# A change to a kernel

A Trainium2 kernel in raw Bass. Each change is traced through the code before it is run; then its result is given, and at the end why.

## The inputs

From the reference program:

~~~python
kernel_name = 'mk_flamingo_gated_d2_seqx_r4_6a84ba'
~~~

The reference program's inputs, by name, type and shape:

~~~text
x: float32 [16, 128, 256]
ctx_1024: float32 [16, 128, 256]
mask_BxSxS2_ff1: float32 [16, 128, 128]
g_xattn: float32 [2]
g_ffn: float32 [2]
L0_xattn_igate_w: float32 [8, 768]
L0_xattn_igate_b: float32 [8]
L0_xattn_fgate_w: float32 [8, 768]
L0_xattn_fgate_b: float32 [8]
L0_xattn_ln_scale: float32 [256]
L0_ffn_router_w: float32 [8, 256]
L0_ffn_expert_bias: float32 [8]
L0_ffn_w1: float32 [8, 512, 256]
L0_ffn_w3: float32 [8, 512, 256]
L0_ffn_w2: float32 [8, 256, 512]
L0_ffn_sw1: float32 [2, 512, 256]
L0_ffn_sw3: float32 [2, 512, 256]
L0_ffn_sw2: float32 [2, 256, 512]
L1_xattn_Wq: float32 [256, 256]
L1_xattn_bq: float32 [256]
L1_xattn_Wk: float32 [256, 256]
L1_xattn_bk: float32 [256]
L1_xattn_Wv: float32 [256, 256]
L1_xattn_bv: float32 [256]
L1_ffn_router_w: float32 [16, 256]
L1_ffn_correction_bias: float32 [16]
L1_ffn_gate_w: float32 [16, 256, 64]
L1_ffn_up_w: float32 [16, 256, 64]
L1_ffn_down_w: float32 [16, 64, 256]
L1_ffn_shared_gate_w: float32 [512, 256]
L1_ffn_shared_up_w: float32 [512, 256]
L1_ffn_shared_down_w: float32 [256, 512]
~~~

## The kernel

This version passes the check below. Parts that the changes do not touch are left out, as marked.

~~~python
from contextlib import ExitStack
import math
import numpy as np
import concourse.bass as bass
from concourse import mybir
F32 = mybir.dt.float32
F32R = mybir.dt.float32r
U32 = mybir.dt.uint32
I32 = mybir.dt.int32
ALU = mybir.AluOpType
ACT = mybir.ActivationFunctionType
AX = mybir.AxisListType
ds = bass.ds
B, S, D = 16, 128, 256
KT = D // 128
T = B * S
CH = 4
NCH = B // CH
NH0, DH0 = 8, 32
NH1, DH1 = 16, 16
HID = 512
HT = HID // 128
# ... lines 23 to 42 left out
def norm_transpose(nc, tag, X, XNT, cst, XN=None, halves=None, beside=None,
                   products=None):
    half = CH // 2
    with ExitStack() as ctx:
        sb = lambda n, s, d=F32: ctx.enter_context(nc.sbuf_tensor(tag + n, s, d))
        sem = lambda n: ctx.enter_context(nc.semaphore(tag + n))
# ... lines 49 to 53 left out
        xn = XN if XN is not None else sb("xn", [128, B, D])
# ... lines 55 to 60 left out
        if beside is not None:
# ... lines 62 to 68 left out
        def _(dve):
            def finish(c):
                dve.wait_ge(std_ready, c + 1)
                dve.reciprocal(rstd[:, c * CH:(c + 1) * CH], std[:, c * CH:(c + 1) * CH])
                dve.drain()
                dve.scalar_tensor_tensor(shift[:, c * CH:(c + 1) * CH], mean_var[:, c * CH:(c + 1) * CH, 0], -1.0,
                                         rstd[:, c * CH:(c + 1) * CH], ALU.mult, ALU.mult).then_inc(rstd_ready, 1)
                for s in range(c * CH, c * CH + half):
                    last = dve.tensor_scalar(xn[:, s, :], X[:, s, :], mean_var[:, s, 0:1], rstd[:, s:s + 1],
                                             ALU.subtract, ALU.mult)
# ... lines 79 to 85 left out
            for c in range(NCH + 1):
                if c < NCH:
                    for s in range(c * CH, (c + 1) * CH):
                        dve.bn_stats(stats[:, s, :], X[:, s, :])
                    dve.drain()
                    for s in range(c * CH, (c + 1) * CH):
# ... lines 92 to 95 left out
                if c >= 2 and halves is not None:
                    low_halves(c - 2)
            if halves is not None:
                low_halves(NCH - 1)
        @block.tensor
        def _(pe):
            if products is not None:
                products.before(pe)
            for c in range(NCH + 1):
                if c < NCH:
# ... lines 106 to 109 left out
                    for k in range(KT):
                        for j in range(CH):
                            last = pe.transpose(turned[c % 2][k][:, j * 128:(j + 1) * 128],
                                                xn[:, c * CH + j, k * 128:(k + 1) * 128], cst[:, C_ID:C_ID + 128])
                    last.then_inc(turned_ready, 1)
                if c >= 1 and products is not None:
# ... lines 116 to 118 left out
        def _(act):
            def normalise(c):
                act.wait_ge(rstd_ready, c + 1)
                for s in range(c * CH + half, (c + 1) * CH):
                    last = act.activation(xn[:, s, :], X[:, s, :], ACT.Identity, bias=shift[:, s:s + 1],
                                          scale=rstd[:, s:s + 1])
                last.then_inc(xn_act, 1)
            def keep(c):
                act.wait_ge(turned_ready, c + 1)
                dst = XNT if halves is None else halves[0]
                for k in range(KT):
                    last = act.copy(dst[:, k, c * 512:(c + 1) * 512], turned[c % 2][k][:])
                last.then_inc(turned_free if halves is None else hi_ready, 1)
            for c in range(NCH + 2):
                if c < NCH:
                    act.wait_ge(var_ready, c + 1)
                    act.activation(std[:, c * CH:(c + 1) * CH], mean_var[:, c * CH:(c + 1) * CH, 1], ACT.Sqrt,
                                   bias=cst[:, C_EPS:C_EPS + 1]).then_inc(std_ready, 1)
                if 1 <= c <= NCH:
# ... lines 138 to 140 left out
class RouterLogits:
# ... lines 142 to 145 left out
    def chunk(self, pe, c):
        E = self.rw.shape[3]
        hi, lo = self.halves
        for s in range(c * CH, (c + 1) * CH):
            at = 2 * s * E
            for k in range(KT):
                tokens = slice(s * 128, (s + 1) * 128)
                pe.matmul(self.logits[:, at:at + 2 * E], hi[:, k, tokens], self.rw[:, :, k, :],
                          start=(s == 0 and k == 0), stop=False, skip_group_check=True)
                pe.matmul(self.logits[:, at:at + E], lo[:, k, tokens], self.rw[:, 0, k, :],
                          start=False, stop=(k == KT - 1), skip_group_check=True)
class GateProducts:
# ... lines 158 to 169 left out
    def products(self, pe, sequences, src, w, first, last):
        for s in sequences:
            for k in range(KT):
                pe.matmul(self.gate_ps[:, s * 16:(s + 1) * 16], src[:, k, s * 128:(s + 1) * 128], w[:, k, :],
                          start=(first and s == 0 and k == 0), stop=(last and k == KT - 1), skip_group_check=True)
# ... lines 175 to 177 left out
    def chunk(self, pe, c):
        self.products(pe, range(c * CH, (c + 1) * CH), self.XNT, self.wg, False, True)
def gates(nc, gate_ps, cst, bg, AT, ET, m_dram):
    with ExitStack() as ctx:
        sb = lambda n, s, d=F32: ctx.enter_context(nc.sbuf_tensor("g_" + n, s, d))
        sem = lambda n: ctx.enter_context(nc.semaphore("g_" + n))
# ... lines 184 to 209 left out
        def _(dve):
            dve.memset(ones[:], 1.0)
            dve.tensor_tensor(gate_tok[:].rearrange("p g s h -> p s g h"),
                              gate_ps[:, 0:256].rearrange("p (s g h) -> p s g h", s=B, g=2),
                              bg[:].rearrange("p (o g h) -> p o g h", o=1, g=2).broadcast_to([128, B, 2, NH0]),
# ... lines 215 to 219 left out
            dve.scalar_tensor_tensor(absf[:], fg, -1.0, fg, ALU.mult, ALU.max)
# ... lines 221 to 224 left out
            dve.tensor_tensor_scan(cs[:], ones[:], logf[:], 0.0, ALU.mult, ALU.add)
# ... lines 226 to 243 left out
def cell(nc, X, XNT, ctxT_all, ctx_dram, m_dram, cst, AT, ET, g_in, g_tanh, lns, ln_tanh,
         slots_blank):
    PAIRS = B // 2
    with ExitStack() as ctx:
        sb = lambda n, s, d=F32: ctx.enter_context(nc.sbuf_tensor("c_" + n, s, d))
        sem = lambda n: ctx.enter_context(nc.semaphore("c_" + n))
        two = lambda f, n, *a: [f(f"{n}{p}", *a) for p in range(2)]
        val = two(sb, "val", [128, CH, NH0, DH0])
# ... lines 252 to 257 left out
        h = sb("h", [128, B, D])
# ... lines 259 to 269 left out
        def wait(eng, counter, value):
            if value > 0:
                eng.wait_ge(counter, value)
        by_bank = lambda a: a.rearrange("p (r q k t) -> p r q k t", r=4, q=2, k=KT)
        @block.sync
        def _(sp):
            for i in range(PAIRS):
                wait(sp, expo_ready, i - 1)
                for q in range(2):
                    sp.dma_start(mrow[i % 2][:, q].rearrange("p k r t -> p (k r t)"),
                                 m_dram.rearrange("(b h) t -> b (h t)", b=B)[2 * i + q:2 * i + q + 1]
                                 .broadcast_to([128, NH0 * 128])).then_inc(m_loaded[i % 2], 16)
                if i < NCH:
                    wait(sp, v_ready, i - 1)
                    sp.dma_start(val[i % 2][:].rearrange("p s h d -> p s (h d)"),
                                 ctx_dram[i * CH:(i + 1) * CH].rearrange("s p d -> p s d")).then_inc(v_loaded[i % 2], 16)
            sp.wait_ge(slots_blank, 16)
        @block.gpsimd
        def _(pool):
            pool.memset(val1[:, :, :, DH0:DH0 + 1], 1.0)
            for c in range(NCH):
                pool.wait_ge(v_loaded[c % 2], 16 * (c // 2 + 1))
                pool.tensor_copy(val1[:, c * CH:(c + 1) * CH, :, 0:DH0].rearrange("p s h d -> p (s h) d"),
# ... lines 293 to 295 left out
        def _(pe):
            def scores(i):
                wait(pe, cmat_ready, i)
                for q in range(2):
                    tokens = slice((2 * i + q) * 128, (2 * i + q + 1) * 128)
                    for k in range(KT):
                        for r in range(4):
                            strip = slice(32 * r, 32 * r + 32)
                            at = r * 512 + (q * KT + k) * 128
                            last = pe.matmul(score[:, at:at + 128], ctxT_all[strip, k, tokens], XNT[strip, k, tokens],
                                             start=True, stop=True, skip_group_check=True)
                last.then_inc(score_ready, 1)
            def values(i):
                pe.wait_ge(cmat_ready, i + 1)
                pe.wait_ge(v_ready, 2 * i // CH + 1)
                wait(pe, h_ready, i - 1)
                for q in range(2):
                    for k in range(KT):
                        for r in range(4):
                            n = 4 * k + r
                            last = pe.matmul(pv[i % 2][:, q * 512 + n * 33:q * 512 + (n + 1) * 33], cmat[i % 2][:, q, k, r],
                                             val1[:, 2 * i + q, n], start=True, stop=True, skip_group_check=True)
# ... lines 318 to 339 left out
        def _(dve):
            def exponents(i):
                dve.wait_ge(m_loaded[i % 2], 32 * (i // 2 + 1))
                wait(dve, dmat_ready, i - 1)
                dve.tensor_tensor(expo[i % 2][:].rearrange("p q k r t -> p (q k r) t"),
                                  mrow[i % 2][:].rearrange("p q k r t -> p (q k r) t"),
                                  cst[:, C_PEN:C_PEN + 128].rearrange("p (o t) -> p o t", o=1).broadcast_to([128, 16, 128]),
                                  ALU.add).then_inc(expo_ready, 1)
            def weights(i):
# ... lines 349 to 351 left out
                for q in range(2):
                    last = dve.tensor_tensor(cmat[i % 2][:, q].rearrange("p k r t -> p r k t"),
                                             by_bank(score[:])[:, :, q],
                                             dmat[i % 2][:, q].rearrange("p k r t -> p r k t"), ALU.mult)
                last.then_inc(cmat_ready, 1)
            def finish(i):
# ... lines 358 to 367 left out
                for q in range(2):
                    last = dve.tensor_tensor(h[:, 2 * i + q, :].rearrange("p (h d) -> p h d", h=NH0), o[:, q, :, 0:DH0],
                                             rden[:, q].rearrange("p (h o) -> p h o", o=1).broadcast_to([128, NH0, DH0]),
                                             ALU.mult)
# ... lines 372 to 376 left out
            dve.tensor_scalar(ln_tanh[:], lns[:], g_tanh[:, 0:1], None, ALU.mult)
# ... lines 378 to 389 left out
            for s in range(B):
                dve.scalar_tensor_tensor(h[:, s, :], h[:, s, :], hmv[:, s, 0:1], ln_tanh[:], ALU.subtract, ALU.mult)
# ... lines 392 to 394 left out
            for s in range(B):
                dve.scalar_tensor_tensor(X[:, s, :], h[:, s, :], hrstd[:, s:s + 1], X[:, s, :], ALU.mult, ALU.add)
def attention(nc, X, XNT, ctxT_dram, mask_dram, w_dram, bq_dram, bv_dram, cst, tanh_col):
    HH = NH1 // 2
    with ExitStack() as ctx:
        sb = lambda n, s, d=F32: ctx.enter_context(nc.sbuf_tensor("a_" + n, s, d))
        sem = lambda n: ctx.enter_context(nc.semaphore("a_" + n))
        pb = lambda n: ctx.enter_context(nc.psum_tensor("a_" + n, [128, 512], F32))
        two = lambda f, n, *a: [f(f"{n}{p}", *a) for p in range(2)]
        w = sb("w", [128, 3, KT, D])
        bqk = sb("bqk", [128, 2, KT])
        bv = sb("bv", [128, D])
# ... lines 407 to 416 left out
        o_sb = sb("o_sb", [128, D])
        proj = pb("proj")
        score = [[pb(f"score{q}{k}") for k in range(2)] for q in range(2)]
        turned = two(pb, "turned")
        out_ps = pb("out_ps")
# ... lines 422 to 429 left out
        def wait(eng, counter, value):
            if not isinstance(value, int) or value > 0:
                eng.wait_ge(counter, value)
        def over(eng, body):
            body(0, 0)
            body(1, 1)
            with eng.Fori(0, (B - 4) // 2) as i:
# ... lines 437 to 440 left out
        tokens = lambda s: ds(s * 128, 128) if not isinstance(s, int) else slice(s * 128, (s + 1) * 128)
        bc = lambda a, n: a.rearrange("p (h o) -> p h o", o=1).broadcast_to([128, a.shape[1], n])
        rep = lambda a, n: a.rearrange("p (o t) -> p o t", o=1).broadcast_to([128, n, a.shape[1]])
        @block.sync
        def _(sp):
            sp.dma_start(w[:], w_dram.rearrange("w p k n -> p w k n")).then_inc(w_loaded, 16)
            sp.dma_start(bqk[:], bq_dram).then_inc(w_loaded, 16)
            sp.dma_start(bv[:], bv_dram.rearrange("(o n) -> o n", o=1).broadcast_to([128, D])).then_inc(w_loaded, 16)
            def load(s, p):
# ... lines 450 to 452 left out
                sp.dma_start(msk[p][:], mask_dram[ds(s, 1)].rearrange("o q k -> (o q) k")).then_inc(m_loaded[p], 16)
            over(sp, load)
        @block.tensor
        def _(pe):
# ... lines 457 to 498 left out
            def body(s, p, nth):
                first, end = isinstance(s, int) and s == 0, isinstance(s, int) and s == B - 1
# ... lines 501 to 503 left out
                if not first:
# ... lines 505 to 508 left out
                if not first:
# ... lines 510 to 514 left out
            with pe.Fori(0, (B - 4) // 2) as i:
# ... lines 516 to 522 left out
        def _(pool):
# ... lines 524 to 526 left out
            def prepare(s, p, nth):
                pool.wait_ge(m_loaded[p], nth * 16)
                wait(pool, score_free, 2 * s - 2)
                pool.tensor_tensor(msk1[p][:], msk[p][:], cst[:, C_ONE:C_ONE + 1].broadcast_to([128, 128]),
                                   ALU.subtract)
                pool.drain()
                pool.tensor_scalar(pen[p][:], msk1[p][:], 10000.0, None, ALU.mult).then_inc(pen_ready, 1)
                pool.wait_ge(qk_ready, s + 1)
                wait(pool, score_ready, 2 * s - 2)
                for q in range(KT):
                    pool.tensor_tensor(kbd[p][:, q], rep(kT[p][:, q], HH), bc(cst[:, C_BD1:C_BD1 + HH], 128),
                                       ALU.mult).then_inc(kbd_ready, 1)
# ... lines 539 to 544 left out
            with pool.Fori(0, (B - 2) // 2) as i:
# ... lines 546 to 586 left out
        def _(dve):
# ... lines 588 to 594 left out
            def soft(s, p, q):
# ... lines 596 to 600 left out
                for g in range(2):
                    last = dve.scalar_tensor_tensor(sc[p][q][:, 4 * g:4 * g + 4], rep(pen[p][:], 4), math.sqrt(DH1),
                                                    score[q][g][:].rearrange("p (h t) -> p h t", h=4),
                                                    ALU.mult, ALU.add)
                last.then_inc(score_free, 1)
                dve.drain()
                red = dve.tensor_reduce(mx[q][:], sc[p][q][:], AX.X, ALU.max)
# ... lines 608 to 612 left out
            def finish(s):
# ... lines 614 to 617 left out
                dve.tensor_scalar(rs2[:], rs[:], tanh_col, None, ALU.mult)
                dve.drain()
                dve.tensor_tensor(o_sb[:].rearrange("p (h d) -> p h d", h=NH1), o[:, :, 0:DH1], bc(rs2[:], DH1),
                                  ALU.mult).then_inc(out_free, 1)
                dve.drain()
                xs = X[:, ds(s, 1), :].rearrange("p o d -> p (o d)")
                dve.tensor_tensor(xs, xs, o_sb[:], ALU.add)
# ... lines 625 to 634 left out
def top1(dve, src, oh, mx, rev, shape):
    bc = lambda a: a.rearrange("p g (k o) -> p g k o", o=1).broadcast_to(shape)
    dve.tensor_reduce(mx, src, AX.X, ALU.max)
# ... lines 638 to 640 left out
    dve.tensor_tensor(oh, oh, rev, ALU.mult)
    dve.drain()
    dve.tensor_reduce(mx, oh, AX.X, ALU.max)
# ... lines 644 to 646 left out
def route0(nc, ps, bias_dram, cst, slots, slot_weight, tile_expert, tanh_col):
    with ExitStack() as ctx:
        sb = lambda n, s, d=F32: ctx.enter_context(nc.sbuf_tensor("r0_" + n, s, d))
        sem = lambda n: ctx.enter_context(nc.semaphore("r0_" + n))
# ... lines 651 to 664 left out
        def _(sp):
            sp.dma_start(eb[:], bias_dram.rearrange("(o n) -> o n", o=1).broadcast_to([128, E0])).then_inc(loaded, 16)
# ... lines 667 to 679 left out
        def _(dve):
            dve.wait_ge(loaded, 16)
            shape = [128, B, 1, E0]
            rev = cst[:, C_REV:C_REV + E0].rearrange("p (a b e) -> p a b e", a=1, b=1).broadcast_to(shape)
# ... lines 684 to 689 left out
            dve.tensor_tensor(lg[:], oh0[:],
                              eb[:].rearrange("p (a b e) -> p a b e", a=1, b=1).broadcast_to(shape), ALU.add)
            dve.drain()
            dve.tensor_reduce(m1[:], lg[:], AX.X, ALU.max)
            top1(dve, lg[:], oh0[:], scratch[:], rev, shape)
            dve.scalar_tensor_tensor(flat(l2), flat(oh0), -BIG, flat(lg), ALU.mult, ALU.add)
            dve.drain()
            dve.tensor_reduce(m2[:], l2[:], AX.X, ALU.max)
# ... lines 698 to 707 left out
            dve.tensor_scalar(slot_weight[:, :, 0:1], m2[:], tanh_col, None, ALU.mult)
            dve.drain()
            dve.tensor_tensor(slot_weight[:, :, 1:2], slot_weight[:, :, 0:1], e2[:], ALU.mult)
            dve.wait_ge(counts_ready, 1)
            cols = lambda a: a[:].rearrange("p e s -> p (e s)")
            dve.tensor_copy(cols(total), count_ps[:, 128:256])
            dve.drain()
            dve.tensor_tensor_scan(cols(running), cst[:, C_KEEP:C_KEEP + 128], cols(total), 0.0, ALU.mult, ALU.add)
            dve.drain()
            dve.tensor_tensor(over[:], running[:, :, B - 1:B].broadcast_to([128, E0, B]),
                              cst[:, C_STEP:C_STEP + B].rearrange("p (o j) -> p o j", o=1).broadcast_to([128, E0, B]),
                              ALU.is_gt)
            dve.drain()
            dve.tensor_reduce(ntile[:], over[:], AX.X, ALU.add)
            dve.drain()
            dve.tensor_tensor_scan(tile_end[:], cst[:, C_ONES:C_ONES + E0], ntile[:], 0.0, ALU.mult, ALU.add)
# ... lines 724 to 727 left out
            dve.scalar_tensor_tensor(running[:], base[:].rearrange("p (e o) -> p e o", o=1).broadcast_to([128, E0, B]),
                                     128.0, running[:], ALU.mult, ALU.add)
            dve.drain()
            dve.tensor_tensor(cols(pos), count_ps[:, 0:128], cols(running), ALU.add)
            dve.drain()
            for k, oh in enumerate((oh0, oh1)):
                dve.tensor_tensor(total[:].rearrange("p e s -> p s e") if k == 0 else over[:].rearrange("p e s -> p s e"),
                                  oh[:].rearrange("p s b e -> p s (b e)"), pos[:].rearrange("p e s -> p s e"), ALU.mult)
            dve.drain()
            for k, part in enumerate((total, over)):
                dve.tensor_reduce(slot_f[:, :, k:k + 1].rearrange("p s k -> p (s k)"), part[:].rearrange("p e s -> p s e"),
                                  AX.X, ALU.add)
            dve.tensor_tensor(ended[:], cst[0:1, C_TILE:C_TILE + NT].rearrange("p (i o) -> p i o", o=1)
                              .broadcast_to([1, NT, E0]),
                              tile_end[0:1, :].rearrange("p (o e) -> p o e", o=1).broadcast_to([1, NT, E0]), ALU.is_ge)
            dve.drain()
            dve.tensor_copy(slots[:], slot_f[:].rearrange("p s k -> p k s"))
            dve.tensor_reduce(expert_f[:], ended[:], AX.X, ALU.add)
# ... lines 746 to 749 left out
def routed_tiles(nc, W, w_dram, first_late, xg_dram, y_dram, tile_expert, cst):
    with ExitStack() as ctx:
        sb = lambda n, s, d=F32: ctx.enter_context(nc.sbuf_tensor("t_" + n, s, d))
        sem = lambda n: ctx.enter_context(nc.semaphore("t_" + n))
        pb = lambda n: ctx.enter_context(nc.psum_tensor("t_" + n, [128, 512], F32))
        two = lambda f, n, *a: [f(f"{n}{p}", *a) for p in range(2)]
        x = two(sb, "x", [128, D + 1])
        next_dest, dest = two(sb, "next_dest", [128, 1], I32), two(sb, "dest", [128, 1], I32)
        xT = two(sb, "xT", [128, KT, 128])
        act_g = two(sb, "act_g", [128, HID])
        hid = two(sb, "hid", [128, HID])
        hidT = two(sb, "hidT", [128, HT, 128])
        y = two(sb, "y", [128, D])
        gate, up, y_ps = two(pb, "gate"), two(pb, "up"), two(pb, "y_ps")
        x_turned, h_turned = pb("x_turned"), pb("h_turned")
# ... lines 765 to 767 left out
        silu_ready, hid_ready, ht_ready, hidT_ready = sem("silu_ready"), sem("hid_ready"), sem("ht_ready"), sem("hidT_ready")
# ... lines 769 to 771 left out
        def wait(eng, counter, value):
            if not isinstance(value, int) or value > 0:
                eng.wait_ge(counter, value)
        def over(eng, body):
# ... lines 776 to 778 left out
            with eng.Fori(0, pairs) as j:
# ... lines 780 to 785 left out
        def _(sp):
            def load(i, p, nth):
                wait(sp, xt_ready, i - 1)
                wait(sp, dest_ready, i - 1)
                sp.dma_start(x[p][:], xg_dram[ds(i * 128, 128), :]).then_inc(x_loaded[p], 16)
# ... lines 791 to 805 left out
        def _(pe):
# ... lines 807 to 813 left out
            def product(i, p, out, part, ready, e):
                if part == 0:
                    pe.wait_ge(xT_ready, i + 1)
                wait(pe, hid_ready, i - 1)
                for k in range(KT):
                    at = (part * KT + k) * HID
                    last = pe.matmul(out[p][:], xT[p][:, k], W[:, ds(e, 1), at:at + HID],
                                     start=(k == 0), stop=(k == KT - 1))
                last.then_inc(ready, 1)
            def turn_hidden(i, p):
                pe.wait_ge(hid_ready, i + 1)
                wait(pe, hidT_ready, i)
                for h in range(HT):
                    last = pe.transpose(h_turned[:, h * 128:(h + 1) * 128], hid[p][:, h * 128:(h + 1) * 128],
                                        cst[:, C_ID:C_ID + 128])
                last.then_inc(ht_ready, 1)
            def down(i, p, e):
                pe.wait_ge(hidT_ready, i + 1)
                wait(pe, y_ready, i - 1)
                for h in range(HT):
                    at = 2 * KT * HID + h * D
                    last = pe.matmul(y_ps[p][:, 0:D], hidT[p][:, h], W[:, ds(e, 1), at:at + D],
                                     start=(h == 0), stop=(h == HT - 1))
                last.then_inc(down_ready, 1)
            expert = lambda i: pe.value_load(tile_expert[0:1, ds(i, 1)], min_val=0, max_val=E0 - 1)
            def body(i, p, nth):
                e = expert(i)
                if inside(i, NT - 1):
                    e_next = expert(i + 1)
                    product(i + 1, 1 - p, gate, 0, gate_ready, e_next)
                turn_hidden(i, p)
                if inside(i, NT - 1):
                    product(i + 1, 1 - p, up, 1, up_ready, e_next)
# ... lines 847 to 852 left out
            product(0, 0, gate, 0, gate_ready, e0)
            product(0, 0, up, 1, up_ready, e0)
# ... lines 855 to 857 left out
        def _(act):
            def body(i, p, nth):
                act.wait_ge(gate_ready, i + 1)
                wait(act, hid_ready, i - 1)
                act.activation(act_g[p][:], gate[p][:], ACT.Silu).then_inc(silu_ready, 1)
# ... lines 863 to 867 left out
        def _(dve):
            def keep_x(i, p):
                dve.wait_ge(xt_ready, i + 1)
                wait(dve, up_ready, i - 1)
                dve.tensor_copy(xT[p][:].rearrange("p k t -> p (k t)"), x_turned[:, 0:D]).then_inc(xT_ready, 1)
                dve.tensor_copy(next_dest[p][:], x[p][:, D:D + 1].bitcast(I32)).then_inc(dest_ready, 1)
            def body(i, p, nth):
                dve.wait_ge(silu_ready, i + 1)
                dve.wait_ge(up_ready, i + 1)
                wait(dve, ht_ready, i - 1)
                dve.tensor_tensor(hid[p][:], act_g[p][:], up[p][:], ALU.mult).then_inc(hid_ready, 1)
# ... lines 879 to 884 left out
                dve.tensor_scalar(y[p][:], y_ps[p][:, 0:D], 1.0, None, ALU.mult)
# ... lines 886 to 890 left out
def combine(nc, X, y_dram, slot_weight):
    with ExitStack() as ctx:
        picked = ctx.enter_context(nc.sbuf_tensor("m_picked", [128, 2, B, D], F32))
        loaded = [[ctx.enter_context(nc.semaphore(f"m_loaded{c}{k}")) for k in range(2)] for c in range(NCH)]
        block = ctx.enter_context(nc.Block())
        @block.sync
        def _(sp):
            rows = y_dram[0:2 * T, :].rearrange("(k s p) d -> p k s d", k=2, s=B)
            for c in range(NCH):
                for k in range(2):
                    part = slice(c * CH, (c + 1) * CH)
                    sp.dma_start(picked[:, k, part, :], rows[:, k, part, :]).then_inc(loaded[c][k], 16)
        @block.vector
        def _(dve):
            for c in range(NCH):
                for k in range(2):
                    dve.wait_ge(loaded[c][k], 16)
                    for s in range(c * CH, (c + 1) * CH):
                        dve.scalar_tensor_tensor(X[:, s, :], picked[:, k, s, :], slot_weight[:, s, k:k + 1],
                                                 X[:, s, :], ALU.mult, ALU.add)
                    dve.drain()
def route1(nc, ps, beside, bias_dram, cst, comb_dram):
    with ExitStack() as ctx:
        sb = lambda n, s, d=F32: ctx.enter_context(nc.sbuf_tensor("r1_" + n, s, d))
        sem = lambda n: ctx.enter_context(nc.semaphore("r1_" + n))
# ... lines 916 to 929 left out
        def _(sp):
            sp.dma_start(eb[:], bias_dram.rearrange("(o n) -> o n", o=1).broadcast_to([128, E1])).then_inc(loaded, 16)
# ... lines 932 to 952 left out
        def _(dve):
# ... lines 954 to 963 left out
            rev = lambda n, sh: cst[:, C_REV:C_REV + n].rearrange("p (a b e) -> p a b e", a=1, b=1).broadcast_to(sh)
            dve.tensor_tensor(sbias[:], sg[:], eb[:].rearrange("p (o e) -> p o e", o=1).broadcast_to([128, B, E1]),
                              ALU.add)
            dve.drain()
            dve.tensor_reduce(g1[:], in_groups(sbias), AX.X, ALU.max)
            top1(dve, in_groups(sbias), in_groups(oh), gtmp[:], rev(EPG, gshape), gshape)
            dve.scalar_tensor_tensor(flat(cur), flat(oh), -BIG, flat(sbias), ALU.mult, ALU.add)
            dve.drain()
            dve.tensor_reduce(g2[:], in_groups(cur), AX.X, ALU.max)
# ... lines 973 to 976 left out
            dve.scalar_tensor_tensor(flat(gs), flat(gsel), -BIG, flat(gs), ALU.mult, ALU.add)
# ... lines 978 to 981 left out
            dve.tensor_scalar(gs[:], gsel[:], 1.0, BIG, ALU.subtract, ALU.mult)
            dve.drain()
            dve.tensor_tensor(in_groups(cur), in_groups(sbias),
                              gs[:].rearrange("p s (g o) -> p s g o", o=1).broadcast_to(gshape), ALU.add)
            dve.drain()
            for s in range(B):
                dve.max(largest[:, s, :], cur[:, s, :])
            dve.drain()
            dve.memset(largest[:, :, 4:8], -BIG)
            dve.drain()
            for s in range(B):
                dve.match_replace(oh[:, s, :], largest[:, s, :], cur[:, s, :], BIG)
            dve.drain()
            dve.scalar_tensor_tensor(in_groups(sel), in_groups(oh), BIG,
                                     gsel[:].rearrange("p s (g o) -> p s g o", o=1).broadcast_to(gshape),
                                     ALU.is_equal, ALU.mult)
            dve.drain()
            dve.tensor_tensor(sel[:], sel[:], sg[:], ALU.mult)
            dve.drain()
            dve.tensor_reduce(one[:], whole(sel), AX.X, ALU.add)
            dve.drain()
            dve.tensor_scalar(one2[:], one[:], 1e-20, None, ALU.add)
            dve.drain()
            dve.reciprocal(one[:], one2[:])
            dve.drain()
            dve.tensor_tensor(comb[:].rearrange("p e s -> p s e"), sel[:], one[:].broadcast_to([128, B, E1]),
                              ALU.mult).then_inc(comb_ready, 1)
            dve.wait_ge(turned_ready, 1)
            dve.tensor_copy(combT[:].rearrange("p x t -> p (x t)"), ps2[:, 0:256]).then_inc(combT_ready, 1)
class Split:
    def __init__(self, ctx, nc, tag, one):
        self.one = one
        self.jobs = []
        self.loaded = [ctx.enter_context(nc.semaphore(f"{tag}_loaded{p}")) for p in range(3)]
        self.done = ctx.enter_context(nc.semaphore(tag + "_done"))
    def add(self, src, raw, hi, lo, slot, nth, after):
        self.jobs.append((src, raw, hi, lo, slot, nth, after))
    def part(self, jobs):
        return SplitPart(self, jobs)
class SplitPart:
    def __init__(self, split, jobs):
        self.split, self.jobs = split, jobs
    def sync(self, sp):
        for n in self.jobs:
            src, raw, hi, lo, slot, nth, after = self.split.jobs[n]
            if after:
                sp.wait_ge(self.split.done, after)
            sp.dma_start(raw, src).then_inc(self.split.loaded[slot], 16)
    def pool(self, pool):
        for n in self.jobs:
            src, raw, hi, lo, slot, nth, after = self.split.jobs[n]
            pool.wait_ge(self.split.loaded[slot], 16 * nth)
            pool.tensor_tensor(hi, raw, self.split.one.broadcast_to([128, raw.shape[1]]), ALU.mult)
            pool.drain()
            pool.tensor_tensor(lo, raw, hi.bitcast(F32), ALU.subtract).then_inc(self.split.done, 1)
class BesideShared:
    def __init__(self, ctx, nc, XN, W, w_dram, first_late, under_tokens, xg_dram, slots, home, slots_blank):
        self.home, self.slots_blank = home, slots_blank
        self.XN, self.W, self.w_dram, self.first_late, self.under_tokens = XN, W, w_dram, first_late, under_tokens
        self.xg_dram, self.slots = xg_dram, slots
        self.scattered = ctx.enter_context(nc.semaphore("e_scattered"))
        self.w_loaded = ctx.enter_context(nc.semaphore("e_w_loaded"))
    def pool(self, pool):
        pool.wait_ge(self.slots_blank, 16)
        for k in range(2):
            if k > 0:
                pool.wait_ge(self.scattered, 16 * k * B)
            pool.tensor_copy(self.XN[:, :, D:D + 1].bitcast(I32), self.home[:, k, :].rearrange("p (s o) -> p s o", o=1))
            pool.drain()
            for s in range(B):
                pool.indirect_dma_start(self.xg_dram, bass.IndirectOffsetOnAxis(ap=self.slots[:, k, s:s + 1], axis=0),
                                        self.XN[:, s, :], None).then_inc(self.scattered, 16)
        pool.wait_ge(self.scattered, 16 * 2 * B)
    def sync(self, sp):
        for e in range(self.under_tokens, self.first_late):
            sp.dma_start(self.W[:, e, :], self.w_dram[NSH0 + e]).then_inc(self.w_loaded, 16)
        sp.wait_ge(self.scattered, 16 * 2 * B)
        for e in range(self.under_tokens):
            sp.dma_start(self.W[:, e, :], self.w_dram[NSH0 + e]).then_inc(self.w_loaded, 16)
        sp.wait_ge(self.w_loaded, 16 * self.first_late)
# ... lines 1062 to 1082 stand in the diff
        if comb_dram is not None:
            cb_loaded, cb_used = [sem(f"cb_loaded{p}") for p in range(2)], [sem(f"cb_used{p}") for p in range(2)]
        block = ctx.enter_context(nc.Block())
        gate_cols = lambda k, ht: slice(k * HID + ht * 128, k * HID + (ht + 1) * 128)
# ... lines 1087 to 1106 stand in the diff
        if extra is not None:
            @block.gpsimd
            def _(pool):
                extra.pool(pool)
        @block.tensor
        def _(pe):
            pe.sem_inc(h_used, 2)
            def gate_up(c, n):
                b, ht, q = n // HT, n % HT, n % 2
                pe.wait_ge(gu_free, c * U + n + 1)
# ... lines 1117 to 1124 stand in the diff
                if n == 0:
# ... lines 1126 to 1135 stand in the diff
            def pair(c):
                units = [(par, n) for par in range(2) for n in range(U)]
                gate_up(c, 0)
                for (par, n), (last_par, last_n) in zip(units[1:], units):
                    gate_up(c + par, n)
                    down(c + last_par, last_par, last_n)
                down(c + 1, 1, U - 1)
            over_pairs(pe, pair)
        @block.scalar
        def _(act):
            def pair(c):
                for par in range(2):
                    for n in range(U):
# ... lines 1149 to 1155 stand in the diff
            over_pairs(act, pair)
        @block.vector
        def _(dve):
            dve.sem_inc(gu_free, 2)
            dve.sem_inc(y_free, 2)
            if comb_dram is not None:
                for p in range(2):
                    dve.sem_inc(cb_used[p], 1)
            def unit(c, n):
                b, ht, q = n // HT, n % HT, n % 2
# ... lines 1166 to 1177 stand in the diff
                    dve.wait_ge(silu_ready, u + 1)
                    dve.tensor_tensor(hid[q], hid[q], act_g[q], ALU.mult).then_inc(gu_free, 1)
                dve.drain().then_inc(hid_ready, 1)
                dve.wait_ge(hhi_ready, u + 1)
# ... lines 1182 to 1190 stand in the diff
                for n in range(U):
                    unit(c, n)
                for n in range(U):
                    unit(c + 1, n)
                    if n == 1:
                        finish(c, 0)
                finish(c + 1, 1)
            over_pairs(dve, pair)
def program(nc, x, ctx_in, ctxT, mask, consts, token_homes, slot_homes, g_xattn, g_ffn, wg, bg_i, bg_f, ln_scale, rw0, eb0, w0,
            wqkv, bqk, bv, rw1, eb1, w1, out):
    m_dram = nc.dram_tensor("m_rows", (128, 128), F32, kind="Internal").ap()
    xg_dram = nc.dram_tensor("slot_tokens", (NT * 128, D + 1), F32, kind="Internal").ap()
    y_dram = nc.dram_tensor("outputs", (2 * T + NT * 128, D), F32, kind="Internal").ap()
    comb_dram = nc.dram_tensor("comb_rows", (E1, T), F32, kind="Internal").ap()
    with ExitStack() as ctx:
        sb = lambda n, s, d=F32: ctx.enter_context(nc.sbuf_tensor(n, s, d))
        X = sb("X", [128, B, D])
        cst = sb("cst", [128, C_END])
        g_in = sb("g_in", [128, 4])
        g_tanh = sb("g_tanh", [128, 4])
        lns = sb("lns", [128, D])
        ln_tanh = sb("ln_tanh", [128, D])
        home = sb("home", [128, 2, B], I32)
        flat = lambda a: a.rearrange("p k e -> p (k e)")
        slots_blank = ctx.enter_context(nc.semaphore("p_slots_blank"))
        home_loaded = ctx.enter_context(nc.semaphore("p_home_loaded"))
        ctx0 = ctx.enter_context(ExitStack())
        sb0 = lambda n, s, d=F32: ctx0.enter_context(nc.sbuf_tensor(n, s, d))
        XNT, AT, ET = sb0("XNT0", [128, KT, T]), sb0("AT", [128, 128]), sb0("ET", [128, 128])
        ctxT_all, wg_sb, bg_sb = sb0("ctxT_all", [128, KT, T]), sb0("wg_sb", [128, 3 * KT, 16]), sb0("bg_sb", [128, 16])
        blank, slot_home = sb0("blank", [128, NT, D + 1]), sb0("slot_home", [128, NT], I32)
        blank_ready = ctx0.enter_context(nc.semaphore("p_blank_ready"))
        gates_loaded = ctx0.enter_context(nc.semaphore("p_gates_loaded"))
        with nc.semaphore("p_loaded") as loaded, nc.Block() as block:
            @block.gpsimd
            def _(pool):
                pool.memset(blank[:], 0.0)
                pool.wait_ge(home_loaded, 16)
                pool.drain()
                pool.tensor_copy(blank[:, :, D:D + 1].bitcast(I32), slot_home[:].rearrange("p (i o) -> p i o", o=1)
                                 ).then_inc(blank_ready, 1)
            @block.sync
            def _(sp):
                sp.dma_start(X[:], x.rearrange("b p d -> p b d")).then_inc(loaded, 16)
                sp.dma_start(cst[:], consts).then_inc(loaded, 16)
                row = lambda a, n: a.rearrange("(o n) -> o n", o=1).broadcast_to([128, n])
                sp.dma_start(g_in[:, 0:2], row(g_xattn, 2)).then_inc(loaded, 16)
                sp.dma_start(g_in[:, 2:4], row(g_ffn, 2)).then_inc(loaded, 16)
                sp.dma_start(lns[:], row(ln_scale, D)).then_inc(loaded, 16)
                sp.dma_start(wg_sb[:], wg).then_inc(gates_loaded, 16)
                sp.dma_start(bg_sb[:, 0:8], row(bg_i, 8)).then_inc(gates_loaded, 16)
                sp.dma_start(bg_sb[:, 8:16], row(bg_f, 8)).then_inc(gates_loaded, 16)
                sp.dma_start(ctxT_all[:], ctxT).then_inc(gates_loaded, 16)
                sp.dma_start(home[:], token_homes).then_inc(loaded, 16)
                sp.dma_start(slot_home[:], slot_homes).then_inc(home_loaded, 16)
                sp.wait_ge(loaded, 96)
        with nc.psum_tensor("gates", [128, 512], F32) as gate_ps:
            beside = GateProducts(ctx0, nc, gate_ps, XNT, ctxT_all, wg_sb, gates_loaded,
                                  blank, blank_ready, xg_dram, slots_blank)
            norm_transpose(nc, "n0_", X, XNT, cst, beside=beside, products=beside)
            gates(nc, gate_ps, cst, bg_sb, AT[:], ET[:], m_dram)
        cell(nc, X, XNT, ctxT_all, ctx_in, m_dram, cst, AT, ET, g_in, g_tanh, lns, ln_tanh, slots_blank)
        ctx0.close()
        with ExitStack() as ctx1:
            W = ctx1.enter_context(nc.sbuf_tensor("W", [128, E0, WN], F32))
            slots = ctx1.enter_context(nc.sbuf_tensor("slots", [128, 2, B], U32))
            slot_weight = ctx1.enter_context(nc.sbuf_tensor("slot_weight", [128, B, 2], F32))
            tile_expert = ctx1.enter_context(nc.sbuf_tensor("tile_expert", [1, NT], I32))
            under_tokens, first_late = 2, E0 - 1
            raw = [W[:, first_late - 1 - p, :] for p in range(2)]
            head = W[:, 0:under_tokens, :].rearrange("p e n -> p (e n)")
            XN = head[:, 0:B * (D + 1)].rearrange("p (s d) -> p s d", s=B)
            with ExitStack() as ctx2:
                half_of = lambda n, s: [ctx2.enter_context(nc.sbuf_tensor(f"{n}{h}", s, F32R)) for h in ("hi", "lo")]
                halves = half_of("x0", [128, KT, T])
                shared = [half_of(f"sw{b}", [128, WN]) for b in range(NSH0)]
                rw_raw = ctx2.enter_context(nc.sbuf_tensor("rw0_raw", [128, KT * E0], F32))
                rw = ctx2.enter_context(nc.sbuf_tensor("rw0_halves", [128, 2, KT, E0], F32R))
                split = Split(ctx2, nc, "s0", cst[:, C_ONE:C_ONE + 1])
                split.add(rw0.rearrange("p k e -> p (k e)"), rw_raw[:], flat(rw[:, 0]), flat(rw[:, 1]), 2, 1, 0)
# ... lines 1271 to 1274 left out
                norm_transpose(nc, "n1_", X, None, cst, XN[:, :, 0:D], halves, split.part([0, 1, 2]),
# ... lines 1276 to 1279 left out
                feed_forward(nc, "f0_", X, halves, [w[0] for w in shared], [w[1] for w in shared], g_tanh[:, 2:3],
                             None, W[:, first_late, :], extra=beside)
            routed_tiles(nc, W, w0, first_late, xg_dram, y_dram, tile_expert, cst)
            combine(nc, X, y_dram, slot_weight)
        with nc.sbuf_tensor("XNT1", [128, KT, T], F32) as XNT:
            norm_transpose(nc, "n2_", X, XNT, cst)
            attention(nc, X, XNT, ctxT, mask, wqkv, bqk, bv, cst, g_tanh[:, 1:2])
        with ExitStack() as ctx2:
# ... lines 1288 to 1290 left out
            raw = ctx2.enter_context(nc.sbuf_tensor("raw1", [128, 2, WN], F32))
# ... lines 1292 to 1298 left out
            with nc.psum_tensor("logits1", [128, 512], F32) as logits:
                norm_transpose(nc, "n3_", X, None, cst, None, halves, split.part([0, 1, 2]),
                               RouterLogits(logits, halves, rw, split.done))
                route1(nc, logits, split.part([3]), eb1, cst, comb_dram)
            feed_forward(nc, "f1_", X, halves, [w[0] for w in blocks], [w[1] for w in blocks], g_tanh[:, 3:4],
                         comb_dram, raw[:].rearrange("p r n -> p (r n)"))
        with nc.semaphore("stored") as stored, nc.Block() as block:
            @block.sync
            def _(sp):
                sp.dma_start(out.rearrange("b p d -> p b d"), X[:]).then_inc(stored, 16)
# ... lines 1309 to 1326 left out
def kernel(**inputs):
# ... lines 1328 to 1332 left out
    def rows(m):
        return m.reshape(-1, 128, m.shape[-1]).transpose(1, 0, 2)
    def ffn_block(gate, up, down):
        return _np.concatenate([rows(m).reshape(128, -1) for m in (gate, up, down)], axis=1)
# ... lines 1337 to 1341 left out
    for b in range(NB1 - 1):
        e = slice(b * EPB, (b + 1) * EPB)
        w1.append(ffn_block(a["L1_ffn_gate_w"][e].transpose(1, 0, 2).reshape(D, HID),
                            a["L1_ffn_up_w"][e].transpose(1, 0, 2).reshape(D, HID),
                            a["L1_ffn_down_w"][e].reshape(HID, D)))
    wqkv = _np.stack([rows(a["L1_xattn_" + n].T) for n in ("Wq", "Wk", "Wv")])
    bqk = _np.stack([a["L1_xattn_" + n].reshape(KT, 128).T for n in ("bq", "bk")], axis=1)
    feeds = [
        ("x", a["x"]), ("ctx_in", ctx_in), ("ctxT", rows(ctx_in.reshape(T, D).T)), ("mask", a["mask_BxSxS2_ff1"]),
# ... lines 1351 to 1353 left out
        ("g_xattn", a["g_xattn"]), ("g_ffn", a["g_ffn"]), ("wg", rows(gate_w.T)),
        ("bg_i", a["L0_xattn_igate_b"]), ("bg_f", a["L0_xattn_fgate_b"]), ("ln_scale", a["L0_xattn_ln_scale"]),
        ("rw0", rows(a["L0_ffn_router_w"].T)), ("eb0", a["L0_ffn_expert_bias"]), ("w0", _np.stack(w0)),
        ("wqkv", wqkv), ("bqk", bqk), ("bv", a["L1_xattn_bv"]),
        ("rw1", rows(a["L1_ffn_router_w"].T)), ("eb1", a["L1_ffn_correction_bias"]), ("w1", _np.stack(w1)),
# ... lines 1359 to 1365 left out
    args.append(nc.dram_tensor("out_0_dram", (B, S, D), _mybir.dt.float32, kind="ExternalOutput").ap())
# ... lines 1367 to 1369 left out
~~~

## The check

Each version is built for the chip and then run in the instruction-level simulator with its race detector on. The run must end, and the outputs must be finite and agree with the reference within bounds. A version can fail by a data race, a semaphore race, a deadlock, NaN or inf, wrong values, a read of memory that it has not written, or a refusal by the build. The simulator fills memory that was never written with NaN and refuses most reads of bytes that still belong to an earlier tile. The race detector takes semaphore waits and drains, with what follows from them, as order. Queue order serves between TensorE's matmuls and transposes, except in the row-tile case below; on another engine it does not order a compute instruction's write after an earlier compute instruction's read, whatever the distance. It also counts as data races, when nothing orders them, two engines on one PSUM bank and 32-partition quadrant, reads included; two matmuls from different row tiles of one tiling mode into one bank and quadrant; and two Pool instructions in which different Q7 cores both read or both write the same 16 partitions, the cores being counted from each operand's start partition. A wait on an engine's compute instruction covers its earlier compute instructions. Most reads of SBUF or PSUM bytes last written under another tensor's name are refused, padding included.

## Change 1, to the kernel above

~~~diff
--- before.py
+++ after.py
@@ -1062,21 +1062,24 @@
 def feed_forward(nc, tag, X, halves, whi, wlo, tanh_col, comb_dram, plain, extra=None):
     nblocks = len(whi)
     U = nblocks * HT
-    UR = U - HT
+    FS = 2
+    FT = FS * 128
+    NF = B // FS
     with ExitStack() as ctx:
         sb = lambda n, s, d=F32: ctx.enter_context(nc.sbuf_tensor(tag + n, s, d))
         sem = lambda n: ctx.enter_context(nc.semaphore(tag + n))
         pb = lambda n: ctx.enter_context(nc.psum_tensor(tag + n, [128, 512], F32))
         xhi, xlo = halves
-        act_g = [plain[:, p * 512:(p + 1) * 512] for p in range(2)]
-        hid = [plain[:, (2 + p) * 512:(3 + p) * 512] for p in range(2)]
-        hhi = [sb(f"hhi{p}", [128, 512], F32R) for p in range(2)]
-        hlo = [sb(f"hlo{p}", [128, 512], F32R) for p in range(2)]
+        act_g = [plain[:, p * FT:(p + 1) * FT] for p in range(2)]
+        hid = [plain[:, (2 + p) * FT:(3 + p) * FT] for p in range(2)]
+        hhi = [sb(f"hhi{p}", [128, FT], F32R) for p in range(2)]
+        hlo = [sb(f"hlo{p}", [128, FT], F32R) for p in range(2)]
         if comb_dram is not None:
-            cb = [plain[:, 2048 * (1 + p):2048 * (2 + p)].rearrange("p (h t) -> p h t", h=HT) for p in range(2)]
-        gate = [pb(f"gate{p}") for p in range(2)]
-        up = [pb(f"up{p}") for p in range(2)]
-        y = [[pb(f"y{p}{j}") for j in range(2)] for p in range(2)]
+            cb = [plain[:, 2048 + HT * FT * p:2048 + HT * FT * (p + 1)].rearrange("p (h t) -> p h t", h=HT) for p in range(2)]
+        gate_up_ps = [pb(f"gate_up{p}") for p in range(2)]
+        gate = [b[:, 0:FT] for b in gate_up_ps]
+        up = [b[:, FT:2 * FT] for b in gate_up_ps]
+        y = [pb(f"y{p}") for p in range(2)]
         gu_ready, gu_free, silu_ready = sem("gu_ready"), sem("gu_free"), sem("silu_ready")
         hid_ready, hhi_ready, hlo_ready = sem("hid_ready"), sem("hhi_ready"), sem("hlo_ready")
         h_used, y_free = sem("h_used"), sem("y_free")
@@ -1087,20 +1090,20 @@
         up_cols = lambda k, ht: slice((KT + k) * HID + ht * 128, (KT + k) * HID + (ht + 1) * 128)
         down_cols = lambda ht: slice(2 * KT * HID + ht * D, 2 * KT * HID + (ht + 1) * D)
         def over_pairs(eng, body):
-            with eng.Fori(0, NCH // 2) as i:
+            with eng.Fori(0, NF // 2) as i:
                 body(i * 2)
         if comb_dram is not None or extra is not None:
             @block.sync
             def _(sp):
                 if comb_dram is not None:
-                    with sp.Fori(0, NCH) as c:
+                    with sp.Fori(0, NF) as c:
                         for b in range(1, nblocks):
                             slot = b - 1
                             sp.wait_ge(cb_used[slot], c + 1)
                             for h in range(EPB // HT):
                                 rows = comb_dram.rearrange("(b ht two) t -> b ht two t", b=nblocks - 1, two=2)[
-                                    slot:slot + 1, :, h, ds(c * 512, 512)]
-                                sp.dma_start(cb[slot][64 * h:64 * h + 64], rows.broadcast_to([64, HT, 512])
+                                    slot:slot + 1, :, h, ds(c * FT, FT)]
+                                sp.dma_start(cb[slot][64 * h:64 * h + 64], rows.broadcast_to([64, HT, FT])
                                              ).then_inc(cb_loaded[slot], 16)
                 if extra is not None:
                     extra.sync(sp)
@@ -1117,8 +1120,9 @@
                 for out, cols in ((gate, gate_cols), (up, up_cols)):
                     passes = [(w, x, k) for k in range(KT) for w, x in ((whi, xhi), (whi, xlo), (wlo, xhi))]
                     for m, (w, x, k) in enumerate(passes):
-                        last = pe.matmul(out[q][:], w[b][:, cols(k, ht)], x[:, k, ds(c * 512, 512)],
-                                         start=(m == 0), stop=(m == len(passes) - 1))
+                        last = pe.matmul(out[q], w[b][:, cols(k, ht)], x[:, k, ds(c * FT, FT)],
+                                         start=(m == 0 and out is gate), stop=(m == len(passes) - 1),
+                                         skip_group_check=True)
                 last.then_inc(gu_ready, 1)
             def down(c, par, n):
                 b, ht, q = n // HT, n % HT, n % 2
@@ -1126,10 +1130,10 @@
                     pe.wait_ge(y_free, c + 1)
                 for part, h, ready in ((0, hhi, hhi_ready), (1, hlo, hlo_ready)):
                     pe.wait_ge(ready, c * U + n + 1)
-                    for j in range(CH):
+                    for j in range(FS):
                         for w in ((whi, wlo) if part == 0 else (whi,)):
-                            first = n == 0 and part == 0 and w is whi and j % 2 == 0
-                            last = pe.matmul(y[par][j // 2][:, (j % 2) * D:(j % 2 + 1) * D],
+                            first = n == 0 and part == 0 and w is whi and j == 0
+                            last = pe.matmul(y[par][:, j * D:(j + 1) * D],
                                              h[q][:, j * 128:(j + 1) * 128], w[b][:, down_cols(ht)],
                                              start=first, stop=(n == U - 1 and part == 1), skip_group_check=True)
                 last.then_inc(h_used, 1)
@@ -1149,7 +1153,7 @@
                         q = n % 2
                         u = (c + par) * U + n
                         act.wait_ge(gu_ready, u + 1)
-                        act.activation(act_g[q], gate[q][:], ACT.Silu).then_inc(silu_ready, 1)
+                        act.activation(act_g[q], gate[q], ACT.Silu).then_inc(silu_ready, 1)
                         act.wait_ge(hid_ready, u + 1)
                         act.wait_ge(h_used, u + 1)
                         act.copy(hhi[q][:], hid[q]).then_inc(hhi_ready, 1)
@@ -1166,12 +1170,12 @@
                 u = c * U + n
                 if comb_dram is None or b == 0:
                     dve.wait_ge(silu_ready, u + 1)
-                    dve.tensor_tensor(hid[q], act_g[q], up[q][:], ALU.mult).then_inc(gu_free, 1)
+                    dve.tensor_tensor(hid[q], act_g[q], up[q], ALU.mult).then_inc(gu_free, 1)
                 else:
                     dve.wait_ge(gu_ready, u + 1)
                     if ht == 0:
                         dve.wait_ge(cb_loaded[b - 1], c * 32 + 32)
-                    last = dve.tensor_tensor(hid[q], up[q][:], cb[b - 1][:, ht], ALU.mult)
+                    last = dve.tensor_tensor(hid[q], up[q], cb[b - 1][:, ht], ALU.mult)
                     if ht == HT - 1:
                         last.then_inc(cb_used[b - 1], 1)
                     dve.drain()
@@ -1182,9 +1186,9 @@
                 dve.tensor_tensor(hlo[q][:], hid[q], hhi[q][:].bitcast(F32), ALU.subtract).then_inc(hlo_ready, 1)
             def finish(c, par):
                 dve.wait_ge(h_used, (c + 1) * U + 2)
-                for j in range(CH):
-                    xs = X[:, ds(c * CH + j, 1), :].rearrange("p o d -> p (o d)")
-                    last = dve.scalar_tensor_tensor(xs, y[par][j // 2][:, (j % 2) * D:(j % 2 + 1) * D], tanh_col, xs,
+                for j in range(FS):
+                    xs = X[:, ds(c * FS + j, 1), :].rearrange("p o d -> p (o d)")
+                    last = dve.scalar_tensor_tensor(xs, y[par][:, j * D:(j + 1) * D], tanh_col, xs,
                                                     ALU.mult, ALU.add)
                 last.then_inc(y_free, 1)
             def pair(c):
~~~

### Trace

1. The diff, hunk by hunk, all inside `feed_forward`.
- Hunk 1: `UR` removed; `FS = 2`, `FT = 256`, `NF = 8`. `act_g`, `hid`, `hhi`, `hlo` narrow from 512 to 256 columns; `cb` slots move to `2048 + 1024*p`; `gate[p]` and `up[p]` become columns 0:256 and 256:512 of one PSUM tensor `gate_up{p}`; `y` becomes one bank per parity.
- Hunk 2: `over_pairs` runs 4 trips; the SP loop runs 8 trips and loads 256-token rows into `cb`.
- Hunk 3: gate/up matmuls read 256 tokens; `start=(m == 0 and out is gate)`; `skip_group_check=True`.
- Hunk 4: down matmuls over 2 sequences into `y[par]`; `first` needs `j == 0`.
- Hunk 5: Silu reads `gate[q]`.
- Hunk 6: both DVE products read `up[q]`.
- Hunk 7: `finish` covers sequences `c * FS + j`.

2. Is `UR` still used? The printed lines of `feed_forward` and the diff's context do not name it. Nothing shown fails for its absence.

3. SBUF layout in `plain`. `act_g` takes 0:256 and 256:512, `hid` 512:768 and 768:1024, `cb` 2048:3072 and 3072:4096, each viewed as [128, 4, 256]. The ranges are disjoint and end at 4096, below the old end 6144. With `WN` holding 2·KT·HID + HT·D = 2048 + 1024 = 3072, `f0_` needs only 1024 of `W[:, first_late, :]`, and `f1_` has 6144 in `raw`. All views keep the tensor's name, and each is written (Silu, DVE product, DMA) before it is read. SBUF use shrinks.

4. PSUM space. Before: 2 + 2 + 4 = 8 banks. Now: 2 + 2 = 4 banks, each [128, 512] fp32, 2 KiB per partition. Each matmul output is 256 columns inside one bank, which is legal.

5. Loop counts. `c` takes 0, 2, 4, 6 and `c + 1` reaches 7. Tokens `ds(c * 256, 256)` end at 7·256 + 256 = 2048 = T. `finish` sequences end at 7·2 + 1 = 15 = B − 1. The `cb` rows end at 2048 as well. Each trip issues `EPB // HT` DMAs per slot; the row split `two=2` and the partitions `64 * h` give 2 DMAs, so 32 per trip, matching `c * 32 + 32`: 32 for c = 0, 256 for c = 7. SP's `wait_ge(cb_used[slot], c + 1)` is met by the initial increment for c = 0 and by one increment per chunk afterwards, so two trips never share the semaphore in flight. Every unit counter is indexed by `c * U + n` on all engines alike. The counts agree.

6. Written-bits in `gate_up[q]`. Is `up` accumulated onto stale data without its own start? The Trainium skill, "PSUM — Partial Sum Buffer", states that a starting matmul clears the bits over the whole 2 KiB bank on the quadrants it writes, and that a later non-starting matmul overwrites where the bit is clear. The gate's `m == 0` matmul has 128 output partitions, so it clears all four quadrants and both halves. The six gate passes set bits only on 0:256. The first `up` pass finds 256:512 clear and overwrites; five more add. The same page warns that the groups need disjoint columns, and they have them. It also gives matmuls program order, and all use the full 128 rows, so no row tiles are involved. Values are right.

7. Written-bits in `y[par]`. `first` holds for n = 0, part 0, `whi`, j = 0 only. That clears the bank; j = 1 at columns 256:512 then overwrites on its first pass. No later start occurs until the next chunk of that parity, which sits behind `pe.wait_ge(y_free, c + 1)`. With two initial increments, chunk 2 needs 3, the `finish` of chunk 0, which read the same `y[0]`. `finish` waits `h_used >= (c + 1) * U + 2`, the last down of its chunk. Closed by those two waits.

8. PE writes against readers of `gate_up[q]`. PE waits `gu_free >= u + 1`; with two initial increments this is the increment of unit u − 2, which used the same q. In both branches that increment follows `dve.wait_ge(silu_ready, u + 1)` and the DVE read of `up[q]`. So both readers of unit u − 2 are done before the bank is rewritten. ACT waits `gu_ready`, which now covers both halves of its bank. Ordered.

9. ACT against DVE on `gate_up[q]`, branch `comb_dram is None or b == 0`. `dve.wait_ge(silu_ready, u + 1)` stands before `dve.tensor_tensor(hid[q], act_g[q], up[q], ...)`. The Silu read of the bank is complete first. All of `f0_` (called with `None`) takes this branch, and so do units 0 to 3 of each `f1_` chunk. No overlap here.

10. ACT against DVE, the `else` branch. `f1_` is called with `comb_dram`; `cb` and `cb_used` have two slots, and the SP loop runs `range(1, nblocks)`, so blocks with b ≥ 1 exist. Take c = 0, n = 4: b = 1, ht = 0, q = 0, u = 4.
- ACT: `act.wait_ge(gu_ready, 5)`, then `act.activation(act_g[0], gate[0], ACT.Silu)` reads `gate_up0` columns 0:256, all 128 partitions.
- DVE: `dve.wait_ge(gu_ready, 5)`, `dve.wait_ge(cb_loaded[0], 32)`, then `dve.tensor_tensor(hid[0], up[0], cb[0][:, 0], ALU.mult)` reads `gate_up0` columns 256:512, all 128 partitions.
- `dve.wait_ge(silu_ready, u + 1)` comes only after that product and its drain.

Does another wait order them? DVE's last wait on ACT before this read is `hhi_ready >= 4`, the copy of unit 3, which ACT issues before the Silu of unit 4; it covers nothing of unit 4. ACT's `wait_ge(hid_ready, 5)` comes after its Silu. `cb_loaded` derives from SP and from DVE's own `cb_used`. Both reads hang on the same `gu_ready` value and nothing else. Before the change `gate[q]` and `up[q]` were separate banks, which is why this overlap was harmless. Now two engines touch one bank and the same quadrants. The check counts this as a data race, reads included, and the PSUM page reports ScalarE-read against VectorE-read colliding even on disjoint columns. The same pair recurs for n = 5, 6, 7 and later blocks, and in every chunk up to c = 7.

11. Remaining places. The `hhi`, `hlo` and `hid` handshakes (`hid_ready`, `hhi_ready`, `hlo_ready`, `h_used`) are unchanged and shapes match at [128, 256]. The DVE products take one PSUM input each. The `cb` DMA is 64 partitions × 4 × 256 on both sides. A few unchanged lines between hunks (1117 to 1190) are not printed; the printed context shows the `else` branch whole from its first wait to the product.

12. Weighing. Accumulation flags, counts, layouts and space close. `f0_` should run clean through the `silu_ready` wait. The one fault is the unordered ScalarE and VectorE reads of `gate_up{q}` in `f1_` for b ≥ 1, unordered on every schedule, first at c = 0, n = 4. The forecast is a data race, a PSUM bank conflict.

Verdict before the run: it fails with a data race (chance of passing: 4 in 100).

### Result

The version failed with a data race.

~~~text
PsumBankConflict: PSUM bank conflict (core 0): DVE READ(f1_gate_up0) and the earlier Activation READ(f1_gate_up0) both use PSUM bank 0, partitions 0-31, and nothing orders them: the earlier instruction is Activation instruction #590 and engine DVE is only synchronized with Activation instructions through #589.
Prior Instruction I-5678 : ACT Activation wait:S[f1_gu_ready]>=R[Activation_tmp_5675] out=[dt.float32@raw1_set:[[6144, 128], [1, 256]]] in=[dt.float32@f1_gate_up0_set:[[512, 128], [1, 256]], 0, 1, 0] func=ActivationFunctionType.Silu  update:S[f1_silu_ready]++1
Current Instruction I-5872 : DVE TensorTensor wait:S[f1_cb_loaded0]>=R[DVE_tmp_5869] out=[dt.float32@raw1_set+512:[[6144, 128], [1, 256]]] in=[dt.float32@f1_gate_up0_set+256:[[512, 128], [1, 256]], dt.float32@raw1_set+2048:[[6144, 128], [1, 256]]] op=AluOpType.mult 
~~~

## Trying a fix

Step 10 found this. Activation #590, I-5678, is its Silu; DVE I-5872 is its `up[q]` product at column 256 of `f1_gate_up0`. DVE knows Activation only through #589. The product must wait for that unit's `silu_ready`, keeping the shared bank.

~~~diff
--- before.py
+++ after.py
@@ -1173,5 +1173,5 @@
                     dve.tensor_tensor(hid[q], act_g[q], up[q], ALU.mult).then_inc(gu_free, 1)
                 else:
-                    dve.wait_ge(gu_ready, u + 1)
+                    dve.wait_ge(silu_ready, u + 1)
                     if ht == 0:
                         dve.wait_ge(cb_loaded[b - 1], c * 32 + 32)
~~~

The Silu waits for `gu_ready` at u + 1, so its `silu_ready` increment orders both the matmuls and the gate read before the `up` product. The other branch already relies on this. No cycle arises: the Silu needs nothing from DVE's unit u, and the counts stay. The later wait becomes redundant. The main risk is a fault in `f1_` or the unprinted lines that this race hid; banks, loop counts and `cb` ranges appear sound. Chance of passing: 93 in 100.

The patched version passed the check.

The run confirms that the one changed wait clears the conflict and that no second fault shows in the simulator; the patched version was not run on a chip. The patch cures the fault: the wait brings order that was missing. It gives up the overlap of the `up` product with the Silu of the same unit for b ≥ 1, and keeps the shared bank and the 256-token chunks. No other place needs mending in `feed_forward`.

## Why change 1 failed

The rule comes from the check: two engines on one PSUM bank and quadrant need order, reads included, so two readers that wait on the same `gu_ready` value are not ordered. In the original kernel these lines had the same waits, but `gate` and `up` were separate banks.

A chip is exposed as well (not run): the Trainium skill, "PSUM — Partial Sum Buffer", reports that overlapping ScalarE and VectorE reads of one bank and quadrant raise `PSUM_COLLISION` and mostly return wrong data, even on disjoint columns.

The trace in hindsight. Step 10 decided it, and it holds: it gave both instructions, the bank, the columns and the unit before the run. One remark in step 11 is false: the unchanged lines between the hunks are printed with the kernel, so all of `feed_forward` can be read; the verdict does not rest on it. Step 5 took `EPB // HT` = 2 by inference, since `EPB` is not printed, and step 10 inferred blocks with b ≥ 1 from the two `cb` slots. The wait on `f1_cb_loaded0` confirms such a block, and the row length 6144 of `raw1_set` agrees with `WN` = 3072 from step 3. The patched version keeps the flags, counts and layouts of steps 3 to 7 and passes, so they hold in the simulator. The trace named no second fault, and the run showed none.

To carry over. When a change packs two PSUM tensors into one bank, list every engine that reads or writes either half, in every branch, and check that any two accesses by different engines to one quadrant of the bank are ordered; disjoint columns and read-only access do not separate them.
